# A change to a kernel

A Trainium2 kernel in raw Bass. Each change is traced through the code before it is run; then its result is given, and at the end why.

## The inputs

From the reference program:

~~~python
kernel_name = 'mk_adj_resnorm_d1_adj_r2_b3974e'
_drawn_inputs = setup_inputs
def setup_inputs(seed: int=0):
    np.random.seed(seed)
    _w = jnp.asarray
    def _rec_inputs():
        import jax
        import jax.numpy as jnp
        _gk = jax.random.key(seed)
        x = -0.0002928 + 1 * jax.random.normal(jax.random.fold_in(_gk, 1), (2048, 512), jnp.float32)
        _w = (1.0 + jnp.arange(2048, dtype=jnp.float32)) ** (-0.5)
        _w = _w / _w.mean()
        _pij = jnp.clip(0.00195312 * _w[:, None] * _w[None, :], 0.0, 1.0)
        _a = jax.random.uniform(jax.random.fold_in(_gk, 2), (2048, 2048)) < _pij
        _af = _a.astype(jnp.float32)
        adj = _af
        return (x, adj)
    x, adj = _rec_inputs()
    def _L0_gnn_setup():
        import jax, jax.numpy as jnp
        import numpy as np
        N = 2048
        D_IN = 512
        H = 16
        DH = D_IN // H
        ALPHA = 0.2
        MASK_VAL = -65500.0
        key = jax.random.key(seed)
        ks = jax.random.split(key, 7)
        x = jax.random.normal(ks[0], (N, D_IN), dtype=jnp.float32)
        adj = jax.random.randint(ks[1], (N, N), 0, 2).astype(jnp.float32)
        s = 1.0 / np.sqrt(D_IN)
        W_seq = jax.random.normal(ks[2], (D_IN, D_IN), dtype=jnp.float32) * s
        a1 = jax.random.normal(ks[3], (DH,), dtype=jnp.float32) / np.sqrt(DH)
        a2 = jax.random.normal(ks[4], (DH,), dtype=jnp.float32) / np.sqrt(DH)
        W_out = jax.random.normal(ks[5], (D_IN, D_IN), dtype=jnp.float32) * s
        b_out = jax.random.normal(ks[6], (D_IN,), dtype=jnp.float32) * 0.01
        return {'x': x, 'adj': adj, 'W_seq': W_seq, 'a1': a1, 'a2': a2, 'W_out': W_out, 'b_out': b_out}
    _L0_gnn_all = _L0_gnn_setup()
    _L0_gnn_in = {k: v for k, v in _L0_gnn_all.items() if k in ('W_seq', 'a1', 'a2', 'W_out', 'b_out')}
    del _L0_gnn_all
    return {'x': x, 'adj': adj, 'L0_gnn_W_seq': _L0_gnn_in['W_seq'], 'L0_gnn_a1': _L0_gnn_in['a1'], 'L0_gnn_a2': _L0_gnn_in['a2'], 'L0_gnn_W_out': _L0_gnn_in['W_out'], 'L0_gnn_b_out': _L0_gnn_in['b_out']}
def setup_inputs(seed=0):
    import zlib
    import numpy as np
    out = dict(_drawn_inputs(seed))
    spreads = {}
    factors = {'L0_gnn_b_out': 7.183}
    for name, (base, spread) in spreads.items():
        noise = np.random.default_rng([zlib.crc32(name.encode()), seed]).standard_normal(out[name].shape)
        drawn = base * np.exp(spread * noise) if base else spread * noise
        out[name] = jnp.asarray(drawn.astype(out[name].dtype))
    for name, factor in factors.items():
        out[name] = (out[name] * factor).astype(out[name].dtype)
    return out
~~~

## The kernel

This version passes the check below. Parts that the changes do not touch are left out, as marked.

~~~python
from contextlib import ExitStack
import concourse.bass as bass
from concourse import mybir
F32 = mybir.dt.float32
F16 = mybir.dt.float16
U32 = mybir.dt.uint32
I8 = mybir.dt.int8
F8 = mybir.dt.float8e4
ALU = mybir.AluOpType
ACT = mybir.ActivationFunctionType
AX = mybir.AxisListType
P = 128
N, D, H, DH = 2048, 512, 16, 32
NT = N // P
KT = D // P
SLOPE = 0.2
EPS = 1e-5
HW = DH + 1
VW = 2 * HW
LO = (2.0 ** 11, 1.0)
TOP = 2.0 ** 13
TINY = 2.0 ** -100
EDGE = 56.0
BASE = 64.0
RING = NT
GRP = 4
GROUPS = H // GRP
ITB = 3
BANKS = -(-NT // ITB)
BW = ITB * HW
FULL = NT // ITB * ITB
XS, STAGE = 6, 4
FIVE, SIX, SEVEN = (1, 4, 7, 10, 13), (1, 4, 6, 9, 11, 14), (1, 3, 6, 8, 10, 12, 14)
DVE_TILES = (SIX, SIX, SEVEN, SEVEN, SIX, SIX, SIX, FIVE, SIX, SIX, SIX, FIVE, SIX, SEVEN, SEVEN, SEVEN)
MID, MID_AT = (0,) + (2,) * (H - 1), 7
ROUNDS = (4, 4, 4, 4, 4, 4, 4, 4, 4, 4, 4, 4, 5, 5, 6, 0)
SPLITS = ((1, 2, 3), (4,), (5,), (6,), (7,), (8,), (9,), (10,), (11,), (12,), (13,), (14,), (15,), (), (), ())
SUMS_AT = (None, 1) + (4,) * (H - 2)
VALUES_AT = ((0, 5, 10),) + ((1,),) * (H - 1)
HIGH_AT = ((3, 8, 13),) + ((6,),) * (H - 1)
LOW_AT = ((5, 10, 14),) + ((9,),) * (H - 1)
ADJ_SUMS_AT = 6
FINISH_AT = (11, 12, 13)
LAST = 6
def round_range(h):
    first = sum(ROUNDS[:h])
    return range(first, first + ROUNDS[h])
def dve_count(h, jt):
    return sum(len(DVE_TILES[k]) for k in range(h)) + sum(j in DVE_TILES[h] for j in range(jt + 1))
def act_count(h, jt):
    return NT * h + jt + 1 - dve_count(h, jt)
def gat_kernel(nc, x, adj, W_seq, a1, a2, W_out, b_out, out):
    with ExitStack() as ctx:
        def sb(name, shape, dt):
            return ctx.enter_context(nc.sbuf_tensor(name, shape, dt))
        def sem(name):
            return ctx.enter_context(nc.semaphore(name))
        adj8 = sb("adj8", [P, NT, N], I8)
        Vp = sb("Vp", [P, H, NT, 2, VW], F16)
        acc = sb("acc", [P, NT, H * HW], F32)
        abc = sb("abc", [P, 2, N], F32)
        tring = sb("tring", [P, RING, N], I8)
        low = sb("low", [P, 2, NT * HW], F32)
        cab = sb("cab", [P, GRP, 2, NT * HW], F32)
        ab = sb("ab", [P, NT, 2 * H], F32)
        Es = sb("Es", [P, NT, 2, H], F32)
        xp = sb("xp", [P, NT, 2, HW], F32)
        vsc = sb("vsc", [P, H], F32)
        seq = acc[:].rearrange("p t (h c) -> p t h c", c=HW)
        rows = abc[:].rearrange("p r n -> p (r n)")
        xs = rows[:, 0:XS * D].rearrange("p (r n) -> p r n", r=XS)
        xT = rows[:, XS * D:(XS + 2) * D].rearrange("p (r n) -> p r n", r=2)
        aT = abc[0:H, 1, :]
        half = D // 2
        WC = half + H
        flat = Vp[:].rearrange("p h t s c -> p (h t s c)")
        HV = NT * 2 * VW
        stage = flat[:, 0:2 * STAGE * N].bitcast(F32).rearrange("p (r n) -> p r n", r=STAGE)
        Wx = flat[:, 12 * HV:].bitcast(F32)[:, 0:2 * KT * WC].rearrange("p (k s c) -> p k s c", k=KT, s=2)
# ... lines 80 to 82 left out
        ones, mx, diag, mcol = misc[:, 0:P], misc[:, 128:160], misc[:, 160:192], misc[:, 192:193]
        Mb, vinv = misc[:, 196:196 + 2 * H], misc[:, 228:228 + H]
        idf = misc[:, 372:372 + P]
        E = tring[:, NT - 1, :].bitcast(F32).rearrange("p (t s h) -> p t s h", t=NT, s=2)
# ... lines 87 to 90 left out
        a12 = adj8[:, 0, 0:8 * DH].bitcast(F32)
# ... lines 92 to 94 left out
        def pair(k):
            return free[:, 2 * k * D:2 * (k + 1) * D].rearrange("p (r n) -> p r n", r=2)
        xr, hT, zt, et, yt, ot = (pair(k) for k in range(6))
        HID = 4
# ... lines 99 to 106 left out
        sums = ctx.enter_context(nc.psum_tensor("sums", [P, BANKS, 512], F32))
        bank = [sums[:, k, :] for k in range(BANKS)]
        bank += [ctx.enter_context(nc.psum_tensor(f"bank{k}", [P, 512], F32))[:] for k in range(BANKS, 8)]
        turned_a = (bank[0], bank[1], bank[2], bank[4])
        scratch = nc.dram_tensor("a_rows", [H, N], F32, kind="Internal")
        w_loaded, a12_loaded = [sem(f"w_loaded{k}") for k in range(KT)], sem("a12_loaded")
# ... lines 113 to 116 left out
        x_turned, x_copied, seq_made, ab_copied, seq_copied = (
            sem(s) for s in ("x_turned", "x_copied", "seq_made", "ab_copied", "seq_copied"))
        adj_cast, noedge_set, adj_fixed, adj_turned = (sem(s) for s in ("adj_cast", "noedge_set", "adj_fixed", "adj_turned"))
        adj_ready = [sem("adj_ready0"), sem("adj_ready1")]
        a_turned, a_copied = sem("a_turned"), sem("a_copied")
        a_stored = [sem(f"a_stored{c}") for c in range(4)]
        ones_set, mx_part, mx_ready, mx_turned, mcol_ready, diag_ready, mx_spread, Mb_ready = (
            sem(s) for s in ("ones_set", "mx_part", "mx_ready", "mx_turned", "mcol_ready", "diag_ready", "mx_spread", "Mb_ready"))
        e_in, e_out, r_sum, r_in, r_out = (sem(s) for s in ("e_in", "e_out", "r_sum", "r_in", "r_out"))
        vsc_step, e_scaled = sem("vsc_step"), sem("e_scaled")
        xp_made, high_made, v_ready = sem("xp_made"), sem("high_made"), sem("v_ready")
        abc_loaded = [sem("abc_loaded0"), sem("abc_loaded1")]
        above, u_ready, t_ready, t_free = sem("above"), sem("u_ready"), sem("t_ready"), sem("t_free")
# ... lines 130 to 142 left out
        def x_t(t):
            return x_n[t // 2, t % 2]
        def slot(jt):
            return tring[:, jt, :]
        def slot_free(eng, h, jt):
            if h > 0:
                eng.wait_ge(t_free, NT * (h - 1) + jt + 1)
            else:
                eng.wait_ge(adj_turned, NT)
        def row(h):
            return abc[:, h % 2, :]
        def row_loaded(eng, h):
            eng.wait_ge(abc_loaded[h % 2], 16 * (h // 2 + 1) + (48 if h % 2 == 0 else 0))
        @block.sync
        def _(sp):
            def load_x(t):
                if t >= XS:
                    sp.wait_ge(x_turned, t - XS + 1)
                sp.dma_start(xs[:, t % XS, :], x_t(t)).then_inc(x_loaded[t % XS], 16)
            def load_adj(t):
                if t >= STAGE:
                    sp.wait_ge(adj_cast, t - STAGE + 1)
                sp.dma_start(stage[:, t % STAGE, :], adj_n[t // 2, t % 2]).then_inc(adj_loaded[t % STAGE], 16)
            load_x(0)
            for k in range(KT):
                sp.dma_start(Wx[:, k, :, 0:half], W_seq[k * P:(k + 1) * P, :].rearrange("p (s c) -> p s c", s=2)).then_inc(w_loaded[k], 16)
                if k == 0:
                    sp.dma_start(a12[:, 0:DH], a1.rearrange("(o d) -> o d", o=1).partition_broadcast(P)).then_inc(a12_loaded, 16)
                    sp.dma_start(a12[:, DH:2 * DH], a2.rearrange("(o d) -> o d", o=1).partition_broadcast(P)).then_inc(a12_loaded, 16)
            for t in range(1, XS - 2):
                load_x(t)
            for t in range(NT):
                load_adj(t)
                if t + XS - 2 < NT:
                    load_x(t + XS - 2)
            for c in range(4):
                sp.wait_ge(a_copied, c + 1)
                sp.dma_start(scratch[:, c * 512:(c + 1) * 512], aT[:, c * 512:(c + 1) * 512]).then_inc(a_stored[c], 16)
            sp.wait_ge(x_turned, NT)
            for c in range(4):
                sp.wait_ge(a_stored[c], 16)
                sp.dma_start(row(0)[:, c * 512:(c + 1) * 512],
                             scratch[0:1, c * 512:(c + 1) * 512].partition_broadcast(P)).then_inc(abc_loaded[0], 16)
            for h in range(1, H):
                if h == 1:
                    sp.wait_ge(seq_made, NT)
                if h >= 2:
                    sp.wait_ge(t_ready, NT * (h - 1))
                sp.dma_start(row(h), scratch[h:h + 1, :].partition_broadcast(P)).then_inc(abc_loaded[h % 2], 16)
            sp.wait_ge(t_ready, NT * (H - 1))
            sp.dma_start(Wo_sb, W_out.rearrange("(k p) n -> p k n", p=P)).then_inc(wo_loaded, 16)
            sp.wait_ge(t_free, NT * (H - 2))
            sp.dma_start(bout, b_out.rearrange("(o d) -> o d", o=1).partition_broadcast(P)).then_inc(bout_loaded, 16)
            for i in range(NT + 2):
                r = i % 2
                if i < NT:
                    if i >= 2:
                        sp.wait_ge(y_ready, i - 1)
                    sp.dma_start(xr[:, r, :], x_t(i)).then_inc(xr_loaded[r], 16)
                if i >= 2:
                    sp.wait_ge(out_ready, i - 1)
                    sp.dma_start(out_n[(i - 2) // 2, i % 2], ot[:, r, :]).then_inc(stored[r], 16)
            for q in range(2):
                sp.wait_ge(stored[q], 16 * NT // 2)
        @block.tensor
        def _(pe):
            pe.wait_ge(ident, 2)
            def turn_x(t):
                r = t % 2
                pe.wait_ge(x_loaded[t % XS], 16 * (t // XS + 1))
                if t >= 2:
                    pe.wait_ge(x_copied, t - 1)
                for k in range(KT):
                    mm = pe.transpose(bank[r][:, k * P:(k + 1) * P], xs[:, t % XS, k * P:(k + 1) * P], idf)
                mm.then_inc(x_turned, 1)
            def project(t):
                r = t % 2
                pe.wait_ge(x_copied, t + 1)
                if t >= 2:
                    pe.wait_ge(seq_copied, t - 1)
                for k in range(KT):
                    if t == 0:
                        pe.wait_ge(wa_ready, 2 * k + 2)
                    for s in range(2):
                        mm = pe.matmul(bank[2 + 2 * s + r][:, 0:WC], xT[:, r, k * P:(k + 1) * P], Wx[:, k, s, :],
                                       start=(k == 0), stop=(k == KT - 1))
                mm.then_inc(seq_made, 1)
            def turn_adj(it):
                r = it % 2
                pe.wait_ge(adj_fixed, it + 1)
                if it >= 2:
                    pe.wait_ge(adj_ready[r], it // 2)
                for q in range(NT // 2):
                    mm = pe.transpose(bank[6 + r].bitcast(F16)[:, q * P:(q + 1) * P],
                                      tring[:, it, 2 * q * P:2 * (q + 1) * P].bitcast(F16), idh)
                mm.then_inc(adj_turned, 1)
            def turn_a(tiles):
                for t in tiles:
                    mm = pe.transpose(turned_a[t // 4][0:H, t % 4 * P:(t % 4 + 1) * P], ab[:, t, 0:H], idf)
                    if t % 4 == 3:
                        mm.then_inc(a_turned, 1)
            turn_x(0)
            for t in range(NT - 1):
                turn_x(t + 1)
                project(t)
                turn_adj(t)
            pe.wait_ge(x_copied, NT)
            pe.wait_ge(ab_copied, NT // 2)
            turn_a(range(0, NT // 2))
            project(NT - 1)
            pe.wait_ge(seq_copied, NT - 1)
            turn_a(range(NT // 2, NT - 1))
            turn_adj(NT - 1)
            pe.wait_ge(ab_copied, NT)
            turn_a(range(NT - 1, NT))
            pe.wait_ge(mx_ready, 1)
            pe.wait_ge(a_copied, 1)
            pe.transpose(bank[0][0:2 * H, 0:P], mx, idf).then_inc(mx_turned, 1)
            pe.wait_ge(ones_set, 1)
            pe.wait_ge(diag_ready, 1)
            pe.wait_ge(a_copied, 2)
            pe.matmul(bank[1][:, 0:2 * H], ones[0:2 * H, :], diag[0:2 * H, :], start=True, stop=True).then_inc(mx_spread, 1)
            pe.wait_ge(a_copied, 4)
            pe.wait_ge(seq_copied, NT)
            pe.wait_ge(Mb_ready, 1)
            for s in range(2):
                pe.wait_ge(adj_ready[s], NT // 2)
            def mask_products(h, jt, tiles):
                for it in tiles:
                    b, c = it // ITB, it % ITB
                    mm = pe.matmul(bank[b][:, 0:4 * BW].rearrange("p (v c w) -> p v c w", v=4, c=ITB)[:, :, c, :],
                                   slot(jt)[:, it * P:(it + 1) * P].bitcast(F8), Vp[:, h, jt, :, :],
                                   start=(jt == 0 and c == 0), stop=(jt == NT - 1), skip_group_check=True)
                return mm
            def adj_products(s):
                it, g = s % NT, s // NT
                pe.wait_ge(v_ready, GRP * (g + 1) + 1)
                if s >= 2:
                    pe.wait_ge(adj_copied, s - 1)
                for jt in range(NT):
                    for part in range(2):
                        mm = pe.matmul(bank[6 + s % 2][:, 0:GRP * HW], adj8[:, jt, it * P:(it + 1) * P].bitcast(F8),
                                       Vp[:, GRP * g:GRP * (g + 1), jt, part, HW:VW],
                                       start=(jt == 0 and part == 0), stop=(jt == NT - 1 and part == 1))
                mm.then_inc(adj_done, 1)
            for h in range(H):
                pe.wait_ge(v_ready, h + 2 if h > 0 else 1)
                if h > 0:
                    pe.wait_ge(joined, h)
# ... lines 292 to 313 left out
            for i in range(NT + 1):
                if i < NT:
# ... lines 316 to 318 left out
                    for k in range(KT):
                        mm = pe.transpose(bank[6 + i % 2][:, k * P:(k + 1) * P], hid[:, i % HID, k * P:(k + 1) * P], idl)
                    mm.then_inc(h_turned, 1)
                if i >= 1:
                    q = (i - 1) % 2
# ... lines 324 to 328 left out
                    for k in range(KT):
                        mm = pe.matmul(bank[q], hT[:, q, k * P:(k + 1) * P], Wo_sb[:, k, :],
                                       start=(k == 0), stop=(k == KT - 1))
                    mm.then_inc(z_made, 1)
        @block.scalar
        def _(act):
            def copy_x(t):
                r = t % 2
                act.wait_ge(x_turned, t + 1)
                if t >= 2:
                    act.wait_ge(seq_made, t - 1)
                act.copy(xT[:, r, :], bank[r]).then_inc(x_copied, 1)
            def cast_adj(it):
                r = it % 2
                act.wait_ge(adj_loaded[it % STAGE], 16 * (it // STAGE + 1))
                if it >= 2:
                    act.wait_ge(noedge_set, it - 1)
                act.activation(tring[:, it, :], stage[:, it % STAGE, :], ACT.Copy, bias=BASE, scale=EDGE,
                               accum_out=deg[:, r:r + 1]).then_inc(adj_cast, 1)
            def copy_adj(it):
                act.wait_ge(adj_turned, it + 1)
                turned = bank[7].bitcast(I8).rearrange("p (q i s) -> p q s i", q=NT // 2, s=2)
                act.activation(adj8[:].rearrange("p (q s) n -> p q s n", s=2)[:, :, :, it * P:(it + 1) * P],
                               turned, ACT.Copy, bias=-BASE).then_inc(adj_ready[1], 1)
            copy_x(0)
            for t in range(NT):
                if t + 1 < NT:
                    copy_x(t + 1)
                cast_adj(t)
                if t % 2 == 0 and t > 0:
                    copy_adj(t - 1)
            def copy_a(c):
                act.wait_ge(a_turned, c + 1)
                act.copy(aT[:, c * 512:(c + 1) * 512], turned_a[c][0:H, :]).then_inc(a_copied, 1)
            for c in range(4):
                copy_a(c)
            copy_adj(NT - 1)
            act.wait_ge(e_in, 1)
            act.activation(E[:, :, 1, :], E[:, :, 0, :], ACT.Exp, scale=-SLOPE).then_inc(e_out, 1)
            act.wait_ge(e_out, 1)
            act.activation(E[:, :, 0, :], E[:, :, 0, :], ACT.Exp, scale=-1.0).then_inc(e_out, 1)
            def split_high(k, tiles=slice(0, NT)):
                act.wait_ge(xp_made, k + 2 if k > 0 else tiles.stop // (NT // 2))
                for s in range(2):
                    high = act.activation(Vp[:, k, tiles, 0, s * HW:(s + 1) * HW], xp[:, tiles, s, :], ACT.Copy, scale=1.0 / LO[s])
                high.then_inc(high_made, 1)
            def copy_adj_sums(s):
                it, g = s % NT, s // NT
                act.wait_ge(adj_done, s + 1)
                act.activation(acc[:, it, GRP * HW * g:GRP * HW * (g + 1)], bank[6 + s % 2][:, 0:GRP * HW],
                               ACT.Copy).then_inc(adj_copied, 1)
            def copy_low(tiles):
                if tiles.stop <= FULL:
                    made = sums[:, tiles.start // ITB:tiles.stop // ITB, 2 * BW:4 * BW].rearrange("p b (s w) -> p s b w", s=2)
                    into = low[:, :, HW * tiles.start:HW * tiles.stop].rearrange("p s (b w) -> p s b w", w=BW)
                else:
                    made = bank[BANKS - 1][:, 2 * BW:4 * BW].rearrange("p (s w) -> p s w", s=2)[:, :, 0:HW]
                    into = low[:, :, HW * FULL:HW * NT]
                return act.activation(into, made, ACT.Copy)
            for h in range(H):
                row_loaded(act, h)
                among, behind = ([], []) if h == 0 else (list(round_range(h - 1)[:MID[h - 1]]), list(round_range(h - 1)[MID[h - 1]:]))
                for jt in range(NT):
                    if jt not in DVE_TILES[h]:
                        slot_free(act, h, jt)
                        if h == 0 and jt == NT - 1:
                            act.wait_ge(e_scaled, 2)
                        act.activation(slot(jt), row(h), ACT.Sign, bias=ab[:, jt, H + h:H + h + 1],
                                       scale=-1.0).then_inc(u_ready, 1)
                    if h == 0 and jt == 0:
                        split_high(0, slice(0, NT // 2))
                        split_high(0, slice(NT // 2, NT))
                    if h == 0 and jt == 3:
                        act.wait_ge(r_in, 1)
                        act.activation(ab[:, :, 0:H], ab[:, :, 0:H], ACT.Exp, scale=SLOPE - 1.0).then_inc(r_out, 1)
                    if jt < ADJ_SUMS_AT and among:
                        copy_adj_sums(among.pop(0))
# ... lines 406 to 431 left out
        def _(dve):
# ... lines 433 to 442 left out
            def fix_adj(it):
                r, rows = it % 2, tring[:, it, :].bitcast(U32)
                dve.wait_ge(adj_cast, it + 1)
                dve.tensor_scalar(noedge[:, 4 * r:4 * r + 4], deg[:, r:r + 1].to_broadcast([P, 4]), N * BASE, EDGE,
                                  ALU.is_equal, ALU.mult).then_inc(noedge_set, 1)
                dve.wait_ge(noedge_set, it + 1)
                dve.tensor_tensor(rows, rows, noedge[:, 4 * r:4 * r + 4].bitcast(U32).to_broadcast([P, N // 4]),
                                  ALU.bitwise_or).then_inc(adj_fixed, 1)
            def copy_ab(t):
                r = t % 2
                dve.wait_ge(seq_made, t + 1)
                dve.tensor_copy(ab[:, t, 0:H], bank[2 + r][:, half:WC])
                dve.tensor_scalar(ab[:, t, H:2 * H], bank[4 + r][:, half:WC], -1.0, None, ALU.mult).then_inc(ab_copied, 1)
                for s in range(2):
                    dve.tensor_reduce(nbs[:, t, s * H // 2:(s + 1) * H // 2],
                                      bank[2 + 2 * s + r][:, 0:half].rearrange("p (h d) -> p h d", d=DH), AX.X, ALU.max,
                                      apply_absolute_value=True).then_inc(mx_part, 1)
            def copy_seq(t):
                for s in range(2):
                    copied = dve.tensor_copy(seq[:, t, s * H // 2:(s + 1) * H // 2, 0:DH],
                                             bank[2 + 2 * s + t % 2][:, 0:half].rearrange("p (h d) -> p h d", d=DH))
                copied.then_inc(seq_copied, 1)
            def largest(c):
                dve.wait_ge(ab_copied, 4 * c + 4)
                dve.wait_ge(mx_part, 8 * c + 8 + 2 * c)
                dve.tensor_reduce(mxc[:, c, 0:H], ab[:, 4 * c:4 * c + 4, H:2 * H].rearrange("p t h -> p h t"), AX.X, ALU.min,
                                  negate=True).then_inc(mx_part, 1)
                dve.tensor_reduce(mxc[:, c, H:2 * H], nbs[:, 4 * c:4 * c + 4].rearrange("p t h -> p h t"), AX.X,
                                  ALU.max).then_inc(mx_part, 1)
            def copy_adj(it):
                dve.wait_ge(adj_turned, it + 1)
                turned = bank[6].bitcast(I8).rearrange("p (q i s) -> p q s i", q=NT // 2, s=2)
                dve.tensor_scalar(adj8[:].rearrange("p (q s) n -> p q s n", s=2)[:, :, :, it * P:(it + 1) * P],
                                  turned, -BASE, None, ALU.add).then_inc(adj_ready[0], 1)
            for t in range(NT):
                fix_adj(t)
                if t % 2 == 1:
                    copy_adj(t - 1)
                copy_ab(t)
                if t < NT - 1:
                    copy_seq(t)
                if t % 4 == 3:
                    largest(t // 4)
            dve.wait_ge(mx_part, 10 * (NT // 4))
            dve.tensor_reduce(mx, mxc.rearrange("p c k -> p k c"), AX.X, ALU.max).then_inc(mx_ready, 1)
            copy_seq(NT - 1)
            dve.wait_ge(mx_turned, 1)
            dve.tensor_reduce(mcol[0:2 * H, :], bank[0][0:2 * H, 0:P], AX.X, ALU.max).then_inc(mcol_ready, 1)
            dve.wait_ge(mcol_ready, 1)
            dve.tensor_scalar(diag[0:2 * H, :], idf[0:2 * H, 0:2 * H], mcol[0:2 * H, :], None, ALU.mult).then_inc(diag_ready, 1)
            dve.wait_ge(mx_spread, 1)
            dve.tensor_copy(Mb, bank[1][:, 0:2 * H]).then_inc(Mb_ready, 1)
            dve.wait_ge(Mb_ready, 1)
            Mrow = Mb[:, 0:H].unsqueeze(1).to_broadcast([P, NT, H])
            dve.tensor_tensor(E[:, :, 0, :], ab[:, :, H:2 * H], Mrow, ALU.add).then_inc(e_in, 1)
            dve.tensor_scalar(vsc[:], Mb[:, H:2 * H], TINY, None, ALU.max).then_inc(vsc_step, 1)
            dve.wait_ge(vsc_step, 1)
            dve.tensor_scalar(vsc[:].bitcast(U32), vsc[:].bitcast(U32), 0x7F800000, None, ALU.bitwise_and).then_inc(vsc_step, 1)
            dve.wait_ge(vsc_step, 2)
            dve.reciprocal(vinv, vsc[:]).then_inc(vsc_step, 1)
            dve.wait_ge(vsc_step, 3)
            dve.tensor_scalar(vinv, vinv, TOP, None, ALU.mult).then_inc(vsc_step, 1)
            dve.wait_ge(vsc_step, 4)
            dve.wait_ge(e_out, 2)
            for s in range(2):
                dve.scalar_tensor_tensor(out=Es[:, :, s, :], in0=E[:, :, s, :], scalar=LO[s],
                                         in1=vinv.unsqueeze(1).to_broadcast([P, NT, H]), op0=ALU.mult,
                                         op1=ALU.mult).then_inc(e_scaled, 1)
            dve.wait_ge(seq_copied, NT)
            dve.tensor_copy(seq[:, :, :, DH], vsc[:].unsqueeze(1).to_broadcast([P, NT, H])).then_inc(e_scaled, 1)
            dve.wait_ge(e_scaled, 3)
            def values(k, tiles=slice(0, NT)):
                n = tiles.stop - tiles.start
                dve.tensor_tensor(xp[:, tiles], seq[:, tiles, k, :].unsqueeze(2).to_broadcast([P, n, 2, HW]),
                                  Es[:, tiles, :, k:k + 1].to_broadcast([P, n, 2, HW]), ALU.mult).then_inc(xp_made, 1)
            def split_low(k, tiles=slice(0, NT)):
                dve.wait_ge(high_made, k + 2 if k > 0 else tiles.stop // (NT // 2))
                for s in range(2):
                    low = dve.scalar_tensor_tensor(out=Vp[:, k, tiles, 1, s * HW:(s + 1) * HW],
                                                   in0=Vp[:, k, tiles, 0, s * HW:(s + 1) * HW], scalar=-LO[s],
                                                   in1=xp[:, tiles, s, :], op0=ALU.mult, op1=ALU.add)
                low.then_inc(v_ready, 1)
            def join(h, tiles):
                for s in range(2):
                    if tiles.stop <= FULL:
                        high = sums[:, tiles.start // ITB:tiles.stop // ITB, s * BW:(s + 1) * BW]
                        into, lo = (t[:, HW * tiles.start:HW * tiles.stop].rearrange("p (b w) -> p b w", w=BW)
                                    for t in (cab[:, h % GRP, s], low[:, s]))
                    else:
                        high = bank[BANKS - 1][:, s * BW:s * BW + HW]
                        into, lo = cab[:, h % GRP, s, HW * FULL:], low[:, s, HW * FULL:]
                    both = dve.scalar_tensor_tensor(out=into, in0=lo, scalar=1.0 / LO[s], in1=high, op0=ALU.mult, op1=ALU.add)
                return both
            def finish(step, first, n, done, tiles=slice(0, NT)):
                nt, k = tiles.stop - tiles.start, first % GRP
                part = [cab[:, k:k + n, s, HW * tiles.start:HW * tiles.stop].rearrange("p h (t c) -> p t h c", c=HW) for s in range(2)]
                acc_h, R = seq[:, tiles, first:first + n, :], ab[:, tiles, first:first + n]
                if step == 0:
                    dve.wait_ge(adj_copied, NT * (first // GRP + 1))
                    dve.tensor_tensor(acc_h, acc_h, part[1], ALU.subtract).then_inc(fin_step, 1)
                if step == 1:
                    dve.wait_ge(r_out, 1)
                    dve.wait_ge(fin_step, 3 * done + 1)
                    dve.tensor_tensor(acc_h, acc_h, R.unsqueeze(3).to_broadcast([P, nt, n, HW]), ALU.mult).then_inc(fin_step, 1)
                if step == 2:
                    dve.wait_ge(fin_step, 3 * done + 2)
                    dve.tensor_tensor(acc_h, acc_h, part[0], ALU.add).then_inc(fin_step, 1)
            for q in range(2):
                values(0, slice(q * NT // 2, (q + 1) * NT // 2))
            for h in range(H):
                row_loaded(dve, h)
                def compare(jt):
                    slot_free(dve, h, jt)
                    dve.tensor_scalar(slot(jt), row(h), ab[:, jt, H + h:H + h + 1], -1.0,
                                      ALU.is_gt, ALU.mult).then_inc(above, 1)
# ... lines 558 to 611 left out
            for i in range(NT + 2):
# ... lines 613 to 635 left out
                if i >= 2:
# ... lines 637 to 639 left out
                    dve.tensor_scalar(ot[:, r, :], yt[:, r, :], mv[:, r, 0:1], rstd[:, r:r + 1],
                                      ALU.subtract, ALU.mult).then_inc(out_ready, 1)
        @block.gpsimd
        def _(pool):
            pool.memset(idf, 0.0).then_inc(ident0, 1)
            pool.memset(idh, 0.0).then_inc(ident0, 1)
            pool.wait_ge(ident0, 2)
            for t in (idf, idh):
                pool.affine_select(out=t, in_=t, compare_op=ALU.not_equal, fill=1.0, base=0,
                                   pattern=[[-1, P]], channel_multiplier=1).then_inc(ident, 1)
            pool.wait_ge(a12_loaded, 32)
            for k in range(KT):
                pool.wait_ge(w_loaded[k], 16)
                pool.tensor_tensor(wtmp[1][:, k].rearrange("p (s h) d -> p s h d", s=2),
                                   Wx[:, k, :, 0:half].rearrange("p s (h d) -> p s h d", d=DH),
                                   a12[:, DH:2 * DH].unsqueeze(1).unsqueeze(1).to_broadcast([P, 2, H // 2, DH]), ALU.mult).then_inc(wa_prod[1], 1)
            pool.wait_ge(t_free, NT * (H - 2))
            pool.memset(idl, 0.0).then_inc(ident_l, 1)
            pool.wait_ge(ident_l, 1)
            pool.affine_select(out=idl, in_=idl, compare_op=ALU.not_equal, fill=1.0, base=0,
                               pattern=[[-1, P]], channel_multiplier=1).then_inc(ident_l, 1)
            pool.wait_ge(rden_ready, 1)
            pool.memset(mhalf, -0.5).then_inc(mhalf_set, 1)
            def hidden(i):
                if i >= HID:
                    pool.wait_ge(h_turned, i - HID + 1)
                pool.tensor_tensor(hid[:, i % HID, :].rearrange("p (h d) -> p h d", h=H), seq[:, i, :, 0:DH],
                                   rden[:, i, :].unsqueeze(2).to_broadcast([P, H, DH]), ALU.mult).then_inc(hid_ready, 1)
            def inverse_deviation(i):
                r = i % 2
                pool.wait_ge(mv_ready, i + 1)
                if i >= 2:
                    pool.wait_ge(out_ready, i - 1)
                pool.tensor_scalar(rstd[:, r:r + 1], mv[:, r, 1:2], EPS, None, ALU.add).then_inc(v_eps, 1)
                pool.wait_ge(v_eps, i + 1)
                pool.tensor_tensor(rstd[:, r:r + 1], rstd[:, r:r + 1], mhalf, ALU.pow).then_inc(rstd_ready, 1)
            for i in range(HID):
                if i == ITB:
                    pool.wait_ge(rden_ready, 2)
                hidden(i)
            pool.wait_ge(mhalf_set, 1)
            for i in range(NT):
                if i + HID < NT:
                    hidden(i + HID)
                inverse_deviation(i)
_INS = ["x", "adj", "L0_gnn_W_seq", "L0_gnn_a1", "L0_gnn_a2", "L0_gnn_W_out", "L0_gnn_b_out"]
def kernel(**inputs):
# ... lines 687 to 692 left out
    for name in _INS:
        a = _np.ascontiguousarray(inputs[name])
        arrays[f"in_{name}_dram"] = a
        args.append(nc.dram_tensor(f"in_{name}_dram", a.shape, _mybir.dt.from_np(a.dtype), kind="ExternalInput").ap())
    args.append(nc.dram_tensor("out_0_dram", (N, D), F32, kind="ExternalOutput").ap())
# ... lines 698 to 701 left out
~~~

## The check

Each version is built for the chip and then run in the instruction-level simulator with its race detector on. The run must end, and the outputs must be finite and agree with the reference within bounds. A version can fail by a data race, a semaphore race, a deadlock, NaN or inf, wrong values, a read of memory that it has not written, or a refusal by the build. The simulator fills memory that was never written with NaN and refuses most reads of bytes that still belong to an earlier tile.

## Change 1, to the kernel above

~~~diff
--- before.py
+++ after.py
@@ -27,11 +27,11 @@
 GROUPS = H // GRP
 ITB = 3
 BANKS = -(-NT // ITB)
-BW = ITB * HW
 FULL = NT // ITB * ITB
 XS, STAGE = 6, 4
 FIVE, SIX, SEVEN = (1, 4, 7, 10, 13), (1, 4, 6, 9, 11, 14), (1, 3, 6, 8, 10, 12, 14)
 DVE_TILES = (SIX, SIX, SEVEN, SEVEN, SIX, SIX, SIX, FIVE, SIX, SIX, SIX, FIVE, SIX, SEVEN, SEVEN, SEVEN)
+TURNS = ((), (), (0,), (1,), (2,), (3,), (4, 5), (6, 7)) + tuple((t,) for t in range(8, NT))
 MID, MID_AT = (0,) + (2,) * (H - 1), 7
 ROUNDS = (4, 4, 4, 4, 4, 4, 4, 4, 4, 4, 4, 4, 5, 5, 6, 0)
 SPLITS = ((1, 2, 3), (4,), (5,), (6,), (7,), (8,), (9,), (10,), (11,), (12,), (13,), (14,), (15,), (), (), ())
@@ -60,8 +60,8 @@
         acc = sb("acc", [P, NT, H * HW], F32)
         abc = sb("abc", [P, 2, N], F32)
         tring = sb("tring", [P, RING, N], I8)
-        low = sb("low", [P, 2, NT * HW], F32)
-        cab = sb("cab", [P, GRP, 2, NT * HW], F32)
+        low = sb("low", [P, NT, VW], F32)
+        cab = sb("cab", [P, GRP, NT, VW], F32)
         ab = sb("ab", [P, NT, 2 * H], F32)
         Es = sb("Es", [P, NT, 2, H], F32)
         xp = sb("xp", [P, NT, 2, HW], F32)
@@ -118,12 +118,12 @@
             sem(s) for s in ("x_turned", "x_copied", "seq_made", "ab_copied", "seq_copied"))
         adj_cast, noedge_set, adj_fixed, adj_turned = (sem(s) for s in ("adj_cast", "noedge_set", "adj_fixed", "adj_turned"))
         adj_ready = [sem("adj_ready0"), sem("adj_ready1")]
-        a_turned, a_copied = sem("a_turned"), sem("a_copied")
+        a_turned, a_copied, row0_spread, row0_copied = (sem(s) for s in ("a_turned", "a_copied", "row0_spread", "row0_copied"))
         a_stored = [sem(f"a_stored{c}") for c in range(4)]
         ones_set, mx_part, mx_ready, mx_turned, mcol_ready, diag_ready, mx_spread, Mb_ready = (
             sem(s) for s in ("ones_set", "mx_part", "mx_ready", "mx_turned", "mcol_ready", "diag_ready", "mx_spread", "Mb_ready"))
         e_in, e_out, r_sum, r_in, r_out = (sem(s) for s in ("e_in", "e_out", "r_sum", "r_in", "r_out"))
-        vsc_step, e_scaled = sem("vsc_step"), sem("e_scaled")
+        vsc_step, scales_set, e_scaled = sem("vsc_step"), sem("scales_set"), sem("e_scaled")
         xp_made, high_made, v_ready = sem("xp_made"), sem("high_made"), sem("v_ready")
         abc_loaded = [sem("abc_loaded0"), sem("abc_loaded1")]
         above, u_ready, t_ready, t_free = sem("above"), sem("u_ready"), sem("t_ready"), sem("t_free")
@@ -152,7 +152,10 @@
         def row(h):
             return abc[:, h % 2, :]
         def row_loaded(eng, h):
-            eng.wait_ge(abc_loaded[h % 2], 16 * (h // 2 + 1) + (48 if h % 2 == 0 else 0))
+            if h == 0:
+                eng.wait_ge(row0_copied, 4)
+            else:
+                eng.wait_ge(abc_loaded[h % 2], 16 * ((h + 1) // 2))
         @block.sync
         def _(sp):
             def load_x(t):
@@ -166,9 +169,6 @@
             load_x(0)
             for k in range(KT):
                 sp.dma_start(Wx[:, k, :, 0:half], W_seq[k * P:(k + 1) * P, :].rearrange("p (s c) -> p s c", s=2)).then_inc(w_loaded[k], 16)
-                if k == 0:
-                    sp.dma_start(a12[:, 0:DH], a1.rearrange("(o d) -> o d", o=1).partition_broadcast(P)).then_inc(a12_loaded, 16)
-                    sp.dma_start(a12[:, DH:2 * DH], a2.rearrange("(o d) -> o d", o=1).partition_broadcast(P)).then_inc(a12_loaded, 16)
             for t in range(1, XS - 2):
                 load_x(t)
             for t in range(NT):
@@ -178,11 +178,9 @@
             for c in range(4):
                 sp.wait_ge(a_copied, c + 1)
                 sp.dma_start(scratch[:, c * 512:(c + 1) * 512], aT[:, c * 512:(c + 1) * 512]).then_inc(a_stored[c], 16)
-            sp.wait_ge(x_turned, NT)
             for c in range(4):
                 sp.wait_ge(a_stored[c], 16)
-                sp.dma_start(row(0)[:, c * 512:(c + 1) * 512],
-                             scratch[0:1, c * 512:(c + 1) * 512].partition_broadcast(P)).then_inc(abc_loaded[0], 16)
+            sp.wait_ge(row0_spread, 4)
             for h in range(1, H):
                 if h == 1:
                     sp.wait_ge(seq_made, NT)
@@ -215,18 +213,22 @@
                 for k in range(KT):
                     mm = pe.transpose(bank[r][:, k * P:(k + 1) * P], xs[:, t % XS, k * P:(k + 1) * P], idf)
                 mm.then_inc(x_turned, 1)
-            def project(t):
+            def project(t, columns=slice(0, WC)):
                 r = t % 2
-                pe.wait_ge(x_copied, t + 1)
-                if t >= 2:
-                    pe.wait_ge(seq_copied, t - 1)
+                if columns.start == 0:
+                    pe.wait_ge(x_copied, t + 1)
+                    if t >= 2:
+                        pe.wait_ge(seq_copied, t - 1)
                 for k in range(KT):
-                    if t == 0:
+                    if t == 0 and columns.start == 0:
+                        pe.wait_ge(w_loaded[k], 16)
+                    if t == 0 and columns.start > 0:
                         pe.wait_ge(wa_ready, 2 * k + 2)
                     for s in range(2):
-                        mm = pe.matmul(bank[2 + 2 * s + r][:, 0:WC], xT[:, r, k * P:(k + 1) * P], Wx[:, k, s, :],
-                                       start=(k == 0), stop=(k == KT - 1))
-                mm.then_inc(seq_made, 1)
+                        mm = pe.matmul(bank[2 + 2 * s + r][:, columns], xT[:, r, k * P:(k + 1) * P], Wx[:, k, s, columns],
+                                       start=(k == 0 and columns.start == 0), stop=(k == KT - 1), skip_group_check=(t < 2))
+                if columns.stop == WC:
+                    mm.then_inc(seq_made, 1)
             def turn_adj(it):
                 r = it % 2
                 pe.wait_ge(adj_fixed, it + 1)
@@ -242,10 +244,17 @@
                     if t % 4 == 3:
                         mm.then_inc(a_turned, 1)
             turn_x(0)
-            for t in range(NT - 1):
+            project(0, slice(0, half))
+            turn_x(1)
+            project(1, slice(0, half))
+            turn_x(2)
+            for t in range(2):
+                project(t, slice(half, WC))
+            for t in range(2, NT - 1):
                 turn_x(t + 1)
                 project(t)
-                turn_adj(t)
+                for it in TURNS[t]:
+                    turn_adj(it)
             pe.wait_ge(x_copied, NT)
             pe.wait_ge(ab_copied, NT // 2)
             turn_a(range(0, NT // 2))
@@ -255,14 +264,20 @@
             turn_adj(NT - 1)
             pe.wait_ge(ab_copied, NT)
             turn_a(range(NT - 1, NT))
+            def spread_row0(c):
+                pe.wait_ge(a_copied, c + 1)
+                pe.matmul(turned_a[c], ones[0:1, :], aT[0:1, c * 512:(c + 1) * 512], start=True, stop=True).then_inc(row0_spread, 1)
+            pe.wait_ge(ones_set, 1)
+            spread_row0(0)
             pe.wait_ge(mx_ready, 1)
-            pe.wait_ge(a_copied, 1)
-            pe.transpose(bank[0][0:2 * H, 0:P], mx, idf).then_inc(mx_turned, 1)
-            pe.wait_ge(ones_set, 1)
+            pe.wait_ge(adj_ready[0], NT // 2)
+            pe.transpose(bank[6][0:2 * H, 0:P], mx, idf).then_inc(mx_turned, 1)
+            spread_row0(1)
             pe.wait_ge(diag_ready, 1)
-            pe.wait_ge(a_copied, 2)
-            pe.matmul(bank[1][:, 0:2 * H], ones[0:2 * H, :], diag[0:2 * H, :], start=True, stop=True).then_inc(mx_spread, 1)
-            pe.wait_ge(a_copied, 4)
+            pe.matmul(bank[6][:, 0:2 * H], ones[0:2 * H, :], diag[0:2 * H, :], start=True, stop=True).then_inc(mx_spread, 1)
+            spread_row0(2)
+            spread_row0(3)
+            pe.wait_ge(row0_copied, 4)
             pe.wait_ge(seq_copied, NT)
             pe.wait_ge(Mb_ready, 1)
             for s in range(2):
@@ -270,7 +285,7 @@
             def mask_products(h, jt, tiles):
                 for it in tiles:
                     b, c = it // ITB, it % ITB
-                    mm = pe.matmul(bank[b][:, 0:4 * BW].rearrange("p (v c w) -> p v c w", v=4, c=ITB)[:, :, c, :],
+                    mm = pe.matmul(bank[b][:, c * 2 * VW:(c + 1) * 2 * VW],
                                    slot(jt)[:, it * P:(it + 1) * P].bitcast(F8), Vp[:, h, jt, :, :],
                                    start=(jt == 0 and c == 0), stop=(jt == NT - 1), skip_group_check=True)
                 return mm
@@ -332,6 +347,8 @@
                     mm.then_inc(z_made, 1)
         @block.scalar
         def _(act):
+            act.dma_start(a12[:, 0:DH], a1.rearrange("(o d) -> o d", o=1).partition_broadcast(P)).then_inc(a12_loaded, 16)
+            act.dma_start(a12[:, DH:2 * DH], a2.rearrange("(o d) -> o d", o=1).partition_broadcast(P)).then_inc(a12_loaded, 16)
             def copy_x(t):
                 r = t % 2
                 act.wait_ge(x_turned, t + 1)
@@ -355,18 +372,27 @@
                 if t + 1 < NT:
                     copy_x(t + 1)
                 cast_adj(t)
-                if t % 2 == 0 and t > 0:
-                    copy_adj(t - 1)
+                if t > 0:
+                    for it in TURNS[t - 1]:
+                        if it % 2 == 1:
+                            copy_adj(it)
             def copy_a(c):
                 act.wait_ge(a_turned, c + 1)
                 act.copy(aT[:, c * 512:(c + 1) * 512], turned_a[c][0:H, :]).then_inc(a_copied, 1)
             for c in range(4):
                 copy_a(c)
+            def copy_row0(c):
+                act.wait_ge(row0_spread, c + 1)
+                act.copy(row(0)[:, c * 512:(c + 1) * 512], turned_a[c]).then_inc(row0_copied, 1)
             copy_adj(NT - 1)
+            copy_row0(0)
+            copy_row0(1)
             act.wait_ge(e_in, 1)
             act.activation(E[:, :, 1, :], E[:, :, 0, :], ACT.Exp, scale=-SLOPE).then_inc(e_out, 1)
             act.wait_ge(e_out, 1)
             act.activation(E[:, :, 0, :], E[:, :, 0, :], ACT.Exp, scale=-1.0).then_inc(e_out, 1)
+            copy_row0(2)
+            copy_row0(3)
             def split_high(k, tiles=slice(0, NT)):
                 act.wait_ge(xp_made, k + 2 if k > 0 else tiles.stop // (NT // 2))
                 for s in range(2):
@@ -377,14 +403,17 @@
                 act.wait_ge(adj_done, s + 1)
                 act.activation(acc[:, it, GRP * HW * g:GRP * HW * (g + 1)], bank[6 + s % 2][:, 0:GRP * HW],
                                ACT.Copy).then_inc(adj_copied, 1)
+            def by_bank(tiles):
+                return sums[:, tiles.start // ITB:tiles.stop // ITB, 0:ITB * 2 * VW].rearrange("p b (c w) -> p b c w", c=ITB)
             def copy_low(tiles):
-                if tiles.stop <= FULL:
-                    made = sums[:, tiles.start // ITB:tiles.stop // ITB, 2 * BW:4 * BW].rearrange("p b (s w) -> p s b w", s=2)
-                    into = low[:, :, HW * tiles.start:HW * tiles.stop].rearrange("p s (b w) -> p s b w", w=BW)
-                else:
-                    made = bank[BANKS - 1][:, 2 * BW:4 * BW].rearrange("p (s w) -> p s w", s=2)[:, :, 0:HW]
-                    into = low[:, :, HW * FULL:HW * NT]
-                return act.activation(into, made, ACT.Copy)
+                for s in range(2):
+                    if tiles.stop <= FULL:
+                        into = low[:, tiles, s * HW:(s + 1) * HW].rearrange("p (b c) w -> p b c w", c=ITB)
+                        made = by_bank(tiles)[:, :, :, VW + s * HW:VW + (s + 1) * HW]
+                    else:
+                        into, made = low[:, FULL, s * HW:(s + 1) * HW], bank[BANKS - 1][:, VW + s * HW:VW + (s + 1) * HW]
+                    copied = act.activation(into, made, ACT.Copy, scale=1.0 / LO[s])
+                return copied
             for h in range(H):
                 row_loaded(act, h)
                 among, behind = ([], []) if h == 0 else (list(round_range(h - 1)[:MID[h - 1]]), list(round_range(h - 1)[MID[h - 1]:]))
@@ -476,8 +505,10 @@
                                   turned, -BASE, None, ALU.add).then_inc(adj_ready[0], 1)
             for t in range(NT):
                 fix_adj(t)
-                if t % 2 == 1:
-                    copy_adj(t - 1)
+                if t > 0:
+                    for it in TURNS[t - 1]:
+                        if it % 2 == 0:
+                            copy_adj(it)
                 copy_ab(t)
                 if t < NT - 1:
                     copy_seq(t)
@@ -487,11 +518,11 @@
             dve.tensor_reduce(mx, mxc.rearrange("p c k -> p k c"), AX.X, ALU.max).then_inc(mx_ready, 1)
             copy_seq(NT - 1)
             dve.wait_ge(mx_turned, 1)
-            dve.tensor_reduce(mcol[0:2 * H, :], bank[0][0:2 * H, 0:P], AX.X, ALU.max).then_inc(mcol_ready, 1)
+            dve.tensor_reduce(mcol[0:2 * H, :], bank[6][0:2 * H, 0:P], AX.X, ALU.max).then_inc(mcol_ready, 1)
             dve.wait_ge(mcol_ready, 1)
             dve.tensor_scalar(diag[0:2 * H, :], idf[0:2 * H, 0:2 * H], mcol[0:2 * H, :], None, ALU.mult).then_inc(diag_ready, 1)
             dve.wait_ge(mx_spread, 1)
-            dve.tensor_copy(Mb, bank[1][:, 0:2 * H]).then_inc(Mb_ready, 1)
+            dve.tensor_copy(Mb, bank[6][:, 0:2 * H]).then_inc(Mb_ready, 1)
             dve.wait_ge(Mb_ready, 1)
             Mrow = Mb[:, 0:H].unsqueeze(1).to_broadcast([P, NT, H])
             dve.tensor_tensor(E[:, :, 0, :], ab[:, :, H:2 * H], Mrow, ALU.add).then_inc(e_in, 1)
@@ -508,9 +539,9 @@
                 dve.scalar_tensor_tensor(out=Es[:, :, s, :], in0=E[:, :, s, :], scalar=LO[s],
                                          in1=vinv.unsqueeze(1).to_broadcast([P, NT, H]), op0=ALU.mult,
                                          op1=ALU.mult).then_inc(e_scaled, 1)
+            dve.wait_ge(e_scaled, 2)
+            dve.wait_ge(scales_set, 1)
             dve.wait_ge(seq_copied, NT)
-            dve.tensor_copy(seq[:, :, :, DH], vsc[:].unsqueeze(1).to_broadcast([P, NT, H])).then_inc(e_scaled, 1)
-            dve.wait_ge(e_scaled, 3)
             def values(k, tiles=slice(0, NT)):
                 n = tiles.stop - tiles.start
                 dve.tensor_tensor(xp[:, tiles], seq[:, tiles, k, :].unsqueeze(2).to_broadcast([P, n, 2, HW]),
@@ -523,19 +554,16 @@
                                                    in1=xp[:, tiles, s, :], op0=ALU.mult, op1=ALU.add)
                 low.then_inc(v_ready, 1)
             def join(h, tiles):
-                for s in range(2):
-                    if tiles.stop <= FULL:
-                        high = sums[:, tiles.start // ITB:tiles.stop // ITB, s * BW:(s + 1) * BW]
-                        into, lo = (t[:, HW * tiles.start:HW * tiles.stop].rearrange("p (b w) -> p b w", w=BW)
-                                    for t in (cab[:, h % GRP, s], low[:, s]))
-                    else:
-                        high = bank[BANKS - 1][:, s * BW:s * BW + HW]
-                        into, lo = cab[:, h % GRP, s, HW * FULL:], low[:, s, HW * FULL:]
-                    both = dve.scalar_tensor_tensor(out=into, in0=lo, scalar=1.0 / LO[s], in1=high, op0=ALU.mult, op1=ALU.add)
-                return both
+                into, lo = cab[:, h % GRP, tiles, :], low[:, tiles, :]
+                if tiles.stop <= FULL:
+                    high = sums[:, tiles.start // ITB:tiles.stop // ITB, 0:ITB * 2 * VW].rearrange("p b (c w) -> p b c w", c=ITB)[:, :, :, 0:VW]
+                    into, lo = (t.rearrange("p (b c) w -> p b c w", c=ITB) for t in (into, lo))
+                else:
+                    high, into, lo = bank[BANKS - 1][:, 0:VW], cab[:, h % GRP, FULL, :], low[:, FULL, :]
+                return dve.tensor_tensor(into, lo, high, ALU.add)
             def finish(step, first, n, done, tiles=slice(0, NT)):
                 nt, k = tiles.stop - tiles.start, first % GRP
-                part = [cab[:, k:k + n, s, HW * tiles.start:HW * tiles.stop].rearrange("p h (t c) -> p t h c", c=HW) for s in range(2)]
+                part = [cab[:, k:k + n, tiles, s * HW:(s + 1) * HW].rearrange("p h t c -> p t h c") for s in range(2)]
                 acc_h, R = seq[:, tiles, first:first + n, :], ab[:, tiles, first:first + n]
                 if step == 0:
                     dve.wait_ge(adj_copied, NT * (first // GRP + 1))
@@ -653,6 +681,9 @@
                 pool.tensor_tensor(wtmp[1][:, k].rearrange("p (s h) d -> p s h d", s=2),
                                    Wx[:, k, :, 0:half].rearrange("p s (h d) -> p s h d", d=DH),
                                    a12[:, DH:2 * DH].unsqueeze(1).unsqueeze(1).to_broadcast([P, 2, H // 2, DH]), ALU.mult).then_inc(wa_prod[1], 1)
+            pool.wait_ge(vsc_step, 2)
+            pool.wait_ge(seq_copied, NT)
+            pool.tensor_copy(seq[:, :, :, DH], vsc[:].unsqueeze(1).to_broadcast([P, NT, H])).then_inc(scales_set, 1)
             pool.wait_ge(t_free, NT * (H - 2))
             pool.memset(idl, 0.0).then_inc(ident_l, 1)
             pool.wait_ge(ident_l, 1)
~~~

### Trace

1. Hunks in order.
- Constants: `BW` goes; `TURNS` lists which adjacency tiles are turned in trip t.
- `low` becomes [P, 16, 66], `cab` [P, 4, 16, 66].
- New semaphores `row0_spread`, `row0_copied`, `scales_set`.
- `row_loaded`: h = 0 waits `row0_copied` 4; others wait `16 * ((h + 1) // 2)`.
- sync: the a12 loads, the `x_turned` wait and the four row-0 loads go; a `row0_spread` wait comes in.
- tensor: `project` gains column ranges; the start-up order is new; `turn_adj` follows `TURNS`; `spread_row0` is added; mx work moves to bank 6; `mask_products` writes 132 columns per tile.
- scalar: a12 loads, `copy_row0`, `copy_adj` by `TURNS`, new `copy_low`.
- vector: `copy_adj` by `TURNS`, bank 6 reads, the seq scale column goes, `join` and `finish` use the new layout.
- gpsimd: writes the seq scale column.

2. Space: `low` was 2*16*33 = 1056 floats and is 16*66 = 1056; `cab` stays at 4224. No growth. Lines 80 to 106, which may alias these, are partly left out, and the parts left out are not judged.

3. Does split `project` break accumulation? For t = 0 the first call writes columns 0:256 of banks 2 and 4, with `start=(k == 0 and columns.start == 0)`, clearing each whole bank's bits. The second call has start False on columns 256:272: at k = 0 the bits are clear, so it overwrites, and k = 1..3 add. The Trainium skill's PSUM page describes a first matmul clearing the bank and later groups on disjoint columns overwriting. Tile 1 does this in banks 3 and 5. No other matmul touches those banks between. `skip_group_check=(t < 2)` covers the second call's matmuls, which have no `start`. For t >= 2 the call is whole again.

4. Are the weights ready? The first call waits `w_loaded[k]` 16; the second waits `wa_ready` 2k+2. Only the second increments `seq_made`, so readers still see all columns. xT slot 0 is rewritten by `copy_x(2)`, which waits `seq_made` 1, after the second call for tile 0; slot 1 likewise needs 2. The code that fills `Wx[..., half:WC]` is left out.

5. Can the start-up deadlock? PE: turn_x(0), project(0) waits x_copied 1, turn_x(1), project(1) waits 2, turn_x(2) waits 1. ACT: copy_x(0), copy_x(1), cast_adj(0), then copy_x(2), needing x_turned 3 and seq_made 1. PE reaches both without ACT's third copy. Then turn_x(3) needs x_copied 2 and project(2) needs x_copied 3 and seq_copied 1; DVE supplies the latter once seq_made is 1.

6. Trips by `TURNS`: t = 2..5 turn 0, 1, 2, 3; t = 6 turns 4, 5; t = 7 turns 6, 7; t = 8..14 turn themselves; 15 is explicit. In trip 6, turn_adj(4) needs adj_ready[0] 2, i.e. copy_adj(0) and (2), DVE trips 3 and 5. turn_adj(5) needs adj_ready[1] 2: copy_adj(3), ACT trip 6, which first needs copy_x(7), x_turned 8, issued by PE at the head of trip 6. In trip 7, turn_adj(6) needs copy_adj(4) in DVE trip 7; fix_adj(7) before it needs adj_cast 8, behind copy_x(8), served by turn_x(8) at the head of PE trip 7. turn_adj(7) needs ACT's copy_adj(5), same trip. turn_adj(8) needs copy_adj(6), DVE trip 8, likewise. The last even, 14, is copied in DVE trip 15; 15 by ACT's explicit call. Each parity totals 8. No cycle.

7. a12 sits in adj8 tile 0, bytes 0:256. Could copy_adj(0) overwrite it while the products read it? turn_adj(0) follows project(0, second half), which waits `wa_ready` 8. The two loads now come from ACT's queue, still totalling the 32 that Pool awaits.

8. Row 0. `spread_row0(c)` waits a_copied c+1, so copy_a(c) has both read `turned_a[c]` and written aT. Operands: `ones[0:1, :]` and `aT[0:1, ...]`, both fp32 from partition 0; output 512 fp32, exactly one bank. Banks are 0, 1, 2, 4; tile 15's projection lies in 3 and 5, so copy_seq(15) on DVE collides with none. Multiplying by one spreads the value.

9. `copy_row0(c)` writes xs slots 0..3. The readers, turn_x(12..15), precede the spreads on PE, and matmuls complete in order. This also replaces the removed `x_turned` wait. DVE's compare waits row0_copied 4.

10. The h = 1 DMA overwrites aT, xs slots 4 and 5, and xT. Its waits are the four a_stored, `row0_spread` 4 and `seq_made` 16: every reader is finished. Counts: h = 1 → 16, h = 2 → 16, h = 3 → 32, h = 4 → 32, matching one DMA each per parity.

11. Late waits. PE: spread 0, mx_ready, adj_ready[0] 8, transpose, spread 1, diag_ready, spread of maxima, spreads 2 and 3. ACT: copy_a 0..3, copy_adj(15), row0 0 and 1, e_in, both Exp, row0 2 and 3. DVE needs only mx_turned and mx_spread before e_in. No wait of ACT's holds back PE before those. PE then waits row0_copied 4, so the mask products cannot overwrite unread banks.

12. Bank 6: the even adjacency reads are done at adj_ready[0] 8. The second matmul waits diag_ready, after mcol's read. `Mb_ready` gates later users. It closes.

13. Scale column on Pool: SBUF only. It waits vsc_step 2, after the bitwise_and; steps 3 and 4 write vinv. `seq_copied` 16 orders it after the seq copies. DVE waits scales_set 1 before `values`, so every later acc write, behind v_ready and adj_done, follows. Pool's earlier work needs only the loads, so no cycle. `e_scaled` is now 2 at most; printed waits ask 2.

14. Mask layout: c = 2 ends at column 396 of 512. Vp [2, 66] streams high s0, high s1, low s0, low s1; thus low for s begins at 66 + 33s. `copy_low` reads `VW + s * HW`, `join` reads 0:66. The tail is tile 15, bank 5, c = 0. `start` at c = 0 clears before c = 1, 2.

15. Arithmetic: formerly lo * 1/LO[s] + high; now the scale sits in the ACT copy, then an add. The factors are powers of two, so it is equal. `join` has one PSUM input, three free dimensions at most. `copy_low` returns the second ACTIVATE; the Trainium skill calls ScalarE strict FIFO, so an increment on it covers the first too.

16. `finish` takes cab[:, k:k+n, tiles, s*33:(s+1)*33] as [P, nt, n, 33], matching acc_h. Callers of `join` and `copy_low` are left out; the tile groups must be multiples of three as before, since the old form divided by ITB too.

17. Weighing: no printed line gives a race, a cycle or wrong values. The riskiest new access is the row-0 spread through aT and banks 0, 1, 2, 4, closed by `pe.wait_ge(a_copied, c + 1)`, `sp.wait_ge(row0_spread, 4)` and `pe.wait_ge(row0_copied, 4)`. The remaining risk is aliasing in unseen lines. The forecast is a pass.

Verdict before the run: it passes the check (chance of passing: 87 in 100).

### Result

The version passed the check. It also gave the right result on a Trainium2 chip.

## Why change 1 passed

A near version failed with a data race:

~~~text
RaceCondition: Single-core race (core 0)
WRITE(abc) without proper synchronization with prior op READ(abc) which is PE instruction #353, but this WRITE is only synchronized with PE instructions through #352. The current op is SDMA packets on HWDGE queue of SP (qSPDynamicHW) engines 0,1,2,3,4,5,6,7,8,9,10,11,12,13,14,15 (#40 on engine 0).
Prior Instruction I-679 :  PE Matmult wait:S[a_copied]>=1 out=[dt.float32@sums_set:[[3072, 128], [1, 512]]] in=[dt.float32@abc_set+2048:[[4096, 1], [1, 512]], dt.float32@Vp_set+15168:[[16896, 1], [1, 128]]] start_tensor_calc=True stop_tensor_calc=True tile_size=(32, 128) tile_position=(0, 0)  update:S[row0_spread]++1
[cut]
~~~

From that version to this one:

~~~diff
--- before.py
+++ after.py
@@ -181,4 +181,5 @@
             for c in range(4):
                 sp.wait_ge(a_stored[c], 16)
+            sp.wait_ge(row0_spread, 4)
             for h in range(1, H):
                 if h == 1:
~~~

The easiest break is the new reader of `aT`. `spread_row0(c)` reads `aT[0:1, ...]`, which is row 1 of `abc`, and the h = 1 DMA refills that same row through `row(1)`. Before the change only the store DMAs read the finished `aT`, and `a_stored` ordered them; row 0 came back from `scratch`.

Now PE reads it too. Neither `a_stored[c]` nor `seq_made` NT covers that read: both can be met once the copies and the last projection are done, with the spreads still pending. `sp.wait_ge(row0_spread, 4)` closes this, because each of the four matmuls increments the semaphore itself.

The near version lacks only that line. Its message names the SP queue's WRITE(abc) against PE #353, a matmul that waits `a_copied>=1`, reads abc+2048 with 512 columns and increments `row0_spread`. That is `spread_row0(0)`. The write was ordered only through PE #352.

The deciding rule comes from the message and the code: a DMA must be ordered after every reader of the bytes it overwrites, on each engine. The fourth increment covers all four reads, since the Trainium skill's TensorE page says that matmuls complete in program order. In the full version, `row0_copied` 4 likewise holds the mask products off banks 0, 1, 2 and 4.

The trace in hindsight. Step 10 decided it: it lists `aT` among the bytes that the h = 1 DMA overwrites and names `row0_spread` 4 beside the four `a_stored` and `seq_made` 16. Recounted, the `abc_loaded` targets 16, 16, 32, 32, the 396 columns per bank and the `TURNS` trips all agree with the code. Steps 2, 4 and 16 touch left-out lines: the aliases, the fill of `Wx[..., half:WC]`, and the callers of `join` and `copy_low`. Step 16's multiples of three are an inference. The passing run settles those doubts for the simulator, and the chip's right result supports them there.

To carry over. When a DMA round trip is replaced by a matmul that reads the source row on chip, check that the next DMA into that row also waits for the matmul, for instance on its own semaphore, and not only on the stores that read the same row.
